# A change to a kernel

A Trainium2 kernel in Tile for eight cores. Each change is traced through the code before it is run; then its result is given, and at the end why.

## The inputs

From the reference program:

~~~python
kernel_name = 'mk_conv_attn_hybrid_d2_conv_nchw128_bec5f7'
~~~

The reference program's inputs, by name, type and shape, before any split over the cores:

~~~text
x: bfloat16 [32, 128, 32, 32]
L0_conv_weight: bfloat16 [128, 128, 3, 3]
L0_conv_bias: bfloat16 [128]
L1_attn_rx_theta: bfloat16 [8]
L1_attn_ry_theta: bfloat16 [8]
L1_attn_w_comb: bfloat16 [128, 128]
L1_attn_b_comb: bfloat16 [128]
L1_attn_w1: bfloat16 [512, 8]
L1_attn_b1: bfloat16 [512]
L1_attn_w2: bfloat16 [128, 512]
L1_attn_b2: bfloat16 [128]
L1_attn_g1: bfloat16 [128]
L1_attn_beta1: bfloat16 [128]
L1_attn_g2: bfloat16 [128]
L1_attn_beta2: bfloat16 [128]
L1_ffn_router_w: bfloat16 [128, 8]
L1_ffn_router_b: bfloat16 [8]
L1_ffn_expert_w: bfloat16 [8, 128, 128]
L1_ffn_expert_b: bfloat16 [8, 128]
~~~

## The kernel

This version passes the check below.

~~~python
import math
import concourse.bass as bass
import concourse.tile as tile
from concourse import mybir
from concourse.libnrt import PhysicalAddress, get_dma_mask_from_physical, logical_to_physical_core_id
from concourse.masks import make_identity
F32 = mybir.dt.float32
BF = mybir.dt.bfloat16
I32 = mybir.dt.int32
ALU = mybir.AluOpType
AF = mybir.ActivationFunctionType
AX = mybir.AxisListType
TWO_PI = 2.0 * math.pi
MAGIC = 1.5 * 2.0 ** 23
NIMG = 4
SIN_SLOT = 18
BG_PE = 1.5
def input_shard_spec():
    return {"x": (("core_a", "core_b", "hbm"), None, None, None)}
class K:
    def __init__(self, tc, ins, pools):
        self.tc, self.nc, self.ins = tc, tc.nc, ins
        self.cp, self.wp, self.pp = pools
    def ps(self, shape, dt, name):
        return self.pp.tile(shape, dt, name=name, tag="mm", bufs=2)
    def sb(self, shape, dt, name, bufs=1):
        return self.wp.tile(shape, dt, name=name, tag=name, bufs=bufs)
    def setup(self):
        nc, cp, ins = self.nc, self.cp, self.ins
        self.x_sb = []
        for i in range(NIMG):
            self.x_sb.append(cp.tile([128, 1024], BF, name=f"x{i}"))
        wn = self.sb([128, 128, 9], BF, "big", 2)
        nc.sync.dma_start(out=self.x_sb[0][:], in_=ins["x"][0].rearrange("c h w -> c (h w)"))
        nc.scalar.dma_start(out=wn[:], in_=ins["L0_conv_weight"].rearrange("f c h w -> f c (h w)"))
        def bcast(eng, key, n=128):
            t = cp.tile([128, n], BF, name="b_" + key)
            eng.dma_start(out=t[:], in_=ins[key][:].partition_broadcast(128))
            return t
        rx = bcast(nc.scalar, "L1_attn_rx_theta", 8)
        self.convb = bcast(nc.sync, "L0_conv_bias")
        ry = cp.tile([8, 1], BF, name="ry")
        nc.sync.dma_start(out=ry[:], in_=ins["L1_attn_ry_theta"][:].unsqueeze(1))
        for i in range(1, NIMG):
            nc.sync.dma_start(out=self.x_sb[i][:], in_=ins["x"][i].rearrange("c h w -> c (h w)"))
        self.ident = cp.tile([128, 128], BF, name="ident")
        make_identity(nc, self.ident[:])
        self.gavg = cp.tile([128, 128], F32, name="gavg")
        nc.gpsimd.memset(self.gavg[:], 0.25)
        g3 = self.gavg[:].rearrange("p (a b) -> p a b", b=4)
        nc.gpsimd.affine_select(out=g3, in_=g3, compare_op=ALU.is_ge, fill=0.0, base=0,
                                pattern=[[-4, 32], [0, 4]], channel_multiplier=1)
        nc.gpsimd.affine_select(out=g3, in_=g3, compare_op=ALU.is_ge, fill=0.0, base=3,
                                pattern=[[4, 32], [0, 4]], channel_multiplier=-1)
        self.xpad = cp.tile([128, 3, 34, 32], BF, name="xpad")
        xp = self.xpad
        nc.vector.memset(xp[:, :, 0:1, :], 0.0)
        nc.vector.memset(xp[:, :, 33:34, :], 0.0)
        nc.vector.memset(xp[:, 0, :, 0:1], 0.0)
        nc.vector.memset(xp[:, 2, :, 31:32], 0.0)
        iv = cp.tile([128, 1], mybir.dt.int32, name="iv")
        nc.gpsimd.iota(iv[:], pattern=[[0, 1]], base=0, channel_multiplier=1)
        self.wt = cp.tile([128, 9, 128], BF, name="wt")
        for k0, n in ((0, 8), (8, 1)):
            p = self.ps([128, n, 128], BF, "wtp")
            for k in range(n):
                nc.tensor.transpose(p[:, k, :], wn[:, :, k0 + k], self.ident[:])
            nc.vector.tensor_copy(self.wt[:, k0:k0 + n, :], p[:])
        self.hmask = cp.tile([128, 4], F32, name="hmask")
        nc.vector.tensor_single_scalar(out=iv[:], in_=iv[:], scalar=3, op=ALU.arith_shift_right)
        nc.vector.tensor_single_scalar(out=iv[:], in_=iv[:], scalar=3, op=ALU.bitwise_and)
        fv = cp.tile([128, 1], F32, name="fv")
        nc.vector.tensor_copy(fv[:], iv[:])
        for m in range(4):
            nc.vector.tensor_single_scalar(out=self.hmask[:, m:m + 1], in_=fv[:], scalar=float(m), op=ALU.is_equal)
        self.mhalf = cp.tile([128, 8], F32, name="mhalf")
        nc.gpsimd.memset(self.mhalf[:], -0.5)
        self.ones = cp.tile([1, 128], BF, name="ones")
        nc.gpsimd.memset(self.ones[:], 1.0)
        self.thc = cp.tile([128, 8], F32, name="thc")
        nc.vector.tensor_scalar(out=self.thc[:], in0=rx[:], scalar1=1.0 / TWO_PI, scalar2=0.25,
                                op0=ALU.mult, op1=ALU.add)
        self.cry = cp.tile([8, 1], F32, name="cry")
        nc.vector.tensor_scalar(out=self.cry[:], in0=ry[:], scalar1=1.0 / TWO_PI, scalar2=0.25,
                                op0=ALU.mult, op1=ALU.add)
        rk = cp.tile([8, 1], F32, name="rk")
        self.sin_turns(self.cry[:], self.cry[:], rk[:])
        self.qaug = []
        for i in range(2):
            t = cp.tile([128, 8, 17, 16], BF, name=f"qaug{i}")
            nc.gpsimd.memset(t[:], 0.0)
            nc.gpsimd.memset(t[:, :, :, 8:9], 1.0)
            self.qaug.append(t)
        self.X = [cp.tile([128, 28, 4, 128], BF, name=f"X{i}") for i in range(2)]
        self.T = cp.tile([128, 28, 4, 128], BF, name="T")
        self.D = cp.tile([128, 8, 4, 128], BF, name="D")
    def setup2(self):
        nc, cp, ins = self.nc, self.cp, self.ins
        def bcast(key, n=128):
            t = cp.tile([128, n], BF, name="b_" + key)
            nc.gpsimd.dma_start(out=t[:], in_=ins[key][:].partition_broadcast(128))
            return t
        wc = cp.tile([128, 128], BF, name="wc")
        nc.gpsimd.dma_start(out=wc[:], in_=ins["L1_attn_w_comb"][:, :])
        w2n = self.sb([128, 512], BF, "big", 2)
        nc.gpsimd.dma_start(out=w2n[:], in_=ins["L1_attn_w2"][:, :])
        w1n = cp.tile([128, 4, 8], BF, name="w1n")
        nc.gpsimd.dma_start(out=w1n[:], in_=ins["L1_attn_w1"].rearrange("(k p) q -> p k q", p=128))
        b1n = cp.tile([128, 4], BF, name="b1n")
        with nc.allow_non_contiguous_dma(reason="512 element bias"):
            nc.gpsimd.dma_start(out=b1n[:], in_=ins["L1_attn_b1"].rearrange("(k p) -> p k", p=128))
        def row(key):
            t = cp.tile([1, 128], BF, name="r_" + key)
            nc.gpsimd.dma_start(out=t[:], in_=ins[key][:].unsqueeze(0))
            return t
        self.bcomb = row("L1_attn_b_comb")
        self.g1 = bcast("L1_attn_g1")
        self.be1 = bcast("L1_attn_beta1")
        b2 = bcast("L1_attn_b2")
        self.g2 = bcast("L1_attn_g2")
        self.be2 = bcast("L1_attn_beta2")
        self.rb = bcast("L1_ffn_router_b", 8)
        self.rw = cp.tile([128, 8], BF, name="rw")
        nc.gpsimd.dma_start(out=self.rw[:], in_=ins["L1_ffn_router_w"][:, :])
        self.ew = cp.tile([128, 8, 128], BF, name="ew")
        nc.gpsimd.dma_start(out=self.ew[:], in_=ins["L1_ffn_expert_w"].rearrange("e d c -> d e c"))
        self.eb = cp.tile([8, 128], BF, name="eb")
        nc.gpsimd.dma_start(out=self.eb[:], in_=ins["L1_ffn_expert_b"][:, :])
        yield 8
        self.b1 = cp.tile([128, 4], F32, name="b1")
        nc.vector.tensor_copy(self.b1[:], b1n[:])
        p = self.ps([128, 5, 128], BF, "wp5")
        nc.tensor.transpose(p[:, 0, :], wc[:], self.ident[:])
        for k in range(4):
            nc.tensor.transpose(p[:, 1 + k, :], w2n[:, k * 128:(k + 1) * 128], self.ident[:])
        self.w5 = cp.tile([128, 5, 128], BF, name="w5")
        nc.vector.tensor_copy(self.w5[:], p[:])
        self.be1b = cp.tile([128, 128], F32, name="be1b")
        nc.vector.tensor_tensor(out=self.be1b[:], in0=self.be1[:], in1=b2[:], op=ALU.add)
        self.g1z = cp.tile([128, 8], F32, name="g1z")
        nc.vector.tensor_scalar(out=self.g1z[:], in0=self.g1[:, 0:8], scalar1=1.0 / TWO_PI, scalar2=None, op0=ALU.mult)
        self.be1z = cp.tile([128, 8], F32, name="be1z")
        nc.vector.tensor_scalar(out=self.be1z[:], in0=self.be1[:, 0:8], scalar1=1.0 / TWO_PI, scalar2=0.25,
                                op0=ALU.mult, op1=ALU.add)
        yield 0
        p = self.ps([128, 4, 128], BF, "wp1")
        for k in range(4):
            nc.tensor.transpose(p[0:8, k, :], w1n[:, k, :], self.ident[:])
        self.w1t = cp.tile([8, 4, 128], BF, name="w1t")
        nc.vector.tensor_scalar(out=self.w1t[:], in0=p[0:8], scalar1=self.cry[0:8, :], scalar2=None, op0=ALU.mult)
    def sin_turns(self, out, v, k):
        self.turns(v, k)
        self.nc.scalar.activation(out, k, AF.Sin, scale=-TWO_PI)
    def turns(self, v, k):
        nc = self.nc
        nc.vector.tensor_scalar(out=k, in0=v, scalar1=MAGIC, scalar2=None, op0=ALU.add)
        nc.vector.scalar_tensor_tensor(out=k, in0=k, scalar=MAGIC, in1=v, op0=ALU.subtract, op1=ALU.subtract)
    def rstd(self, out, var, eps=None):
        g = self.nc.gpsimd
        if eps is None:
            g.tensor_scalar(out=out, in0=var, scalar1=1e-5, scalar2=None, op0=ALU.add)
        else:
            g.tensor_tensor(out=out, in0=var, in1=eps, op=ALU.add)
        g.tensor_tensor(out=out, in0=out, in1=self.mhalf[:, 0:out.shape[1]] if len(out.shape) == 2 else
                        self.mhalf[:, 0:out.shape[1]].unsqueeze(2), op=ALU.pow)
    def ln_new(self, nm, n=8):
        return (self.sb([128, n, 2], F32, "mv_" + nm, 3), self.sb([128, n, 1], F32, "rs_" + nm, 3),
                self.sb([128, n, 6], F32, f"st{n}", 2))
    def ln_stats(self, L, src, ts):
        nc = self.nc
        mv, rs, st = L
        for t in ts:
            nc.vector.bn_stats(out=st[:, t, :], in_=src[:, t, :])
        for t in ts:
            nc.vector.bn_aggr(out=mv[:, t, :], in_=st[:, t, :])
    def ln_apply(self, eng, dst, src, L, ts=range(8)):
        mv, rs, _ = L
        for t in ts:
            eng.tensor_scalar(out=dst[:, t, :], in0=src[:, t, :], scalar1=mv[:, t, 0:1], scalar2=rs[:, t, :],
                              op0=ALU.subtract, op1=ALU.mult)
    def pe(self, cost):
        while self.budget <= 0:
            yield 0
        self.budget -= cost
    def sin_slot(self):
        while self.slot < SIN_SLOT:
            yield 0
    def pre(self, i, S):
        nc = self.nc
        x = self.x_sb[i]
        st = self.sb([128, 2, 6], F32, "gst", 2)
        for h in range(2):
            nc.vector.bn_stats(out=st[:, h, :], in_=x[:, h * 512:(h + 1) * 512])
        gm = self.sb([128, 2], F32, "gm", 2)
        nc.vector.bn_aggr(out=gm[:], in_=st[:])
        tmp = self.sb([128, 1], F32, "gtmp", 2)
        nc.vector.tensor_mul(tmp[:], gm[:, 0:1], gm[:, 0:1])
        nc.vector.tensor_add(gm[:, 1:2], gm[:, 1:2], tmp[:])
        yield 0
        yield from self.pe(0.1)
        gp = self.ps([128, 2], F32, "gps")
        nc.tensor.matmul(gp[:], lhsT=self.gavg[:], rhs=gm[:], start=True, stop=True)
        gg = self.sb([128, 2], F32, "gg", 2)
        nc.vector.tensor_copy(gg[:], gp[:])
        var = self.sb([128, 1], F32, "gvar", 2)
        nc.vector.tensor_mul(var[:], gg[:, 0:1], gg[:, 0:1])
        nc.vector.tensor_sub(var[:], gg[:, 1:2], var[:])
        rs = self.sb([128, 1], F32, "grs", 2)
        self.rstd(rs[:], var[:])
        yield 1
        xp = self.xpad
        x3 = x[:].rearrange("c (h w) -> c h w", w=32)
        for dst, src in ((xp[:, 1, 1:33, :], x3), (xp[:, 0, 1:33, 1:32], x3[:, :, 0:31]),
                         (xp[:, 2, 1:33, 0:31], x3[:, :, 1:32])):
            nc.vector.tensor_scalar(out=dst, in0=src, scalar1=gg[:, 0:1], scalar2=rs[:],
                                    op0=ALU.subtract, op1=ALU.mult)
        while self.img < i - 1:
            yield 0
        t1 = self.sb([128, 8, 128], F32, "t1", 4)
        L = self.ln_new("a")
        yield 0
        for tq in range(4):
            yield from self.pe(1.32)
            p = self.ps([128, 2, 128], F32, "cps")
            for tt in range(2):
                t = tq * 2 + tt
                r0 = 4 * t
                for k in range(9):
                    di, dj = divmod(k, 3)
                    nc.tensor.matmul(p[:, tt, :], lhsT=xp[:, dj, r0 + di:r0 + di + 4, :].rearrange("c a b -> c (a b)"),
                                     rhs=self.wt[:, k, :], start=k == 0, stop=False)
                nc.tensor.matmul(p[:, tt, :], lhsT=x[:, t * 128:(t + 1) * 128], rhs=self.ident[:],
                                 start=False, stop=True)
            nc.vector.tensor_tensor(out=t1[:, tq * 2:tq * 2 + 2, :], in0=p[:],
                                    in1=self.convb[:].unsqueeze(1).to_broadcast([128, 2, 128]), op=ALU.add)
            self.ln_stats(L, t1, range(tq * 2, tq * 2 + 2))
            yield 0
        self.rstd(L[1][:], L[0][:, :, 1:2])
        yield 1
        c = self.sb([128, 8, 128], F32, "cang", 1)
        kk = self.sb([128, 128, 8], F32, "kk", 1)
        c4 = c[:].rearrange("p t (h d) -> p (t h) d", d=8)
        for hf in range(2):
            sl = slice(hf * 64, hf * 64 + 64)
            self.ln_apply(nc.vector, c, t1, L, range(hf * 4, hf * 4 + 4))
            nc.vector.scalar_tensor_tensor(out=c4[:, sl], in0=c4[:, sl], scalar=1.0 / TWO_PI,
                                           in1=self.thc[:].unsqueeze(1).to_broadcast([128, 64, 8]),
                                           op0=ALU.mult, op1=ALU.add)
            self.turns(c4[:, sl], kk[:, sl])
            yield 0
        yield from self.sin_slot()
        for hf in range(2 if i == 0 else 1):
            sl = slice(hf * 64, hf * 64 + 64) if i == 0 else slice(0, 128)
            nc.scalar.activation(c4[:, sl], kk[:, sl], AF.Sin, scale=-TWO_PI)
        yield 0
        qd = self.sb([128, 8, 16, 8], BF, "qd", 1)
        qa = self.qaug[i % 2]
        g = nc.vector if i == 0 else nc.gpsimd
        for hf in range(2):
            sl = slice(hf * 64, hf * 64 + 64)
            q4 = qd[:].rearrange("p t h d -> p (t h) d")[:, sl]
            ch = c4[:, sl]
            D, Fm, H = kk[:, sl, 0:4], kk[:, sl, 4:6], kk[:, sl, 6:8]
            cv = ch.rearrange("p n (a b) -> p n a b", b=2)
            g.tensor_mul(D, cv[:, :, :, 0], cv[:, :, :, 1])
            dv = D.rearrange("p n (a b) -> p n a b", b=2)
            g.tensor_mul(Fm, dv[:, :, :, 0], dv[:, :, :, 1])
            g.tensor_mul(H[:, :, 0], D[:, :, 1], Fm[:, :, 1])
            g.tensor_mul(q4[:, :, 0], H[:, :, 0], ch[:, :, 1])
            g.tensor_copy(q4[:, :, 1], D[:, :, 0])
            g.tensor_mul(q4[:, :, 2], D[:, :, 0], ch[:, :, 2])
            g.tensor_copy(q4[:, :, 3], Fm[:, :, 0])
            g.tensor_mul(q4[:, :, 4], Fm[:, :, 0], ch[:, :, 4])
            g.tensor_mul(H[:, :, 1], Fm[:, :, 0], D[:, :, 2])
            g.tensor_copy(q4[:, :, 5], H[:, :, 1])
            g.tensor_mul(q4[:, :, 6], H[:, :, 1], ch[:, :, 6])
            g.tensor_mul(q4[:, :, 7], Fm[:, :, 0], Fm[:, :, 1])
            yield 0 if i == 0 else 2
        yield from self.pe(0.55)
        p = self.ps([128, 8, 128], BF, "qtp")
        for t in range(8):
            nc.tensor.transpose(p[:, t, :], qd[:, t, :, :].rearrange("p h d -> p (h d)"), self.ident[:])
        qT = self.sb([128, 1024], BF, "qT", 2)
        nc.vector.tensor_copy(qT[:], p[:].rearrange("p t c -> p (t c)"))
        nc.gpsimd.tensor_copy(qa[:, :, 0:16, 0:8], qd[:])
        S.update(t1=t1, L=L, qa=qa, qT=qT)
    def mask_q(self, S, m):
        q = self.sb([128, 1024], BF, "qTm", 2)
        self.nc.vector.tensor_scalar(out=q[:], in0=S["qT"][:], scalar1=self.hmask[:, m:m + 1], scalar2=None,
                                     op0=ALU.mult)
        S["qm", m] = q
    def scores(self, S, m, chunk, dst):
        nc = self.nc
        qT, qTm = S["qT"], S["qm", m]
        s2 = [self.pp.tile([128, 2, 512], F32, name="S", tag="S", bufs=3) for _ in range(2)]
        segs = []
        for n, (j, r, _) in enumerate(chunk):
            if segs and segs[-1][0] == j and segs[-1][1] + segs[-1][2] == r:
                segs[-1][2] += 1
            else:
                segs.append([j, r, 1, n])
        for j, r, w, n in segs:
            for g in range(4):
                nc.tensor.matmul(s2[g // 2][:, g % 2, n * 128:(n + w) * 128],
                                 lhsT=qTm[32 * g:32 * g + 32, j * 128:(j + 1) * 128],
                                 rhs=qT[32 * g:32 * g + 32, r * 128:(r + w) * 128], start=True, stop=True)
        b0, nb = chunk[0][2], len(chunk)
        for gp in range(2):
            out = dst[:, b0:b0 + nb, 2 * gp:2 * gp + 2, :].rearrange("p b g t -> p g b t")
            nc.scalar.activation(out, s2[gp][:, :, :nb * 128].rearrange("p g (b t) -> p g b t", t=128), AF.Exp,
                                 scale=1.0 / math.sqrt(8.0))
    def attn(self, S, i, m, pump, nxt):
        nc = self.nc
        par = (4 * i + m) % 2
        X, D, T = self.X[par], self.D, self.T
        idx = {}
        for j in range(8):
            for r in range(j + 1, 8):
                idx[(j, r)] = len(idx)
        blocks = [(j, r, n) for (j, r), n in idx.items()]
        done = 0
        for c in range(7):
            ch = blocks[4 * c:4 * c + 4]
            self.scores(S, m, ch, X)
            done += 4
            for j in range(7):
                b0, b1 = idx[(j, j + 1)], idx[(j, 7)] + 1
                if done - 4 < b1 <= done:
                    nc.sync.dma_start_transpose(out=T[:, b0:b1].rearrange("p b g t -> p (b g) t"),
                                                in_=X[:, b0:b1].rearrange("p b g t -> p (b g t)"))
            if c == 5:
                nxt()
            pump()
        for c in range(2):
            ch = [(j, j, j) for j in range(4 * c, 4 * c + 4)]
            self.scores(S, m, ch, D)
            if c == 1:
                self.av_items(S, m, X, D, T, idx)
            pump()
    def av_items(self, S, m, X, D, T, idx):
        nc = self.nc
        qa = S["qa"][:].rearrange("p t h c -> p t (h c)")
        cu = {}
        def quarter(q):
            av = self.ps([128, 2, 128], F32, "av")
            for tt in range(2):
                t = q * 2 + tt
                for r in range(8):
                    for g in range(4):
                        if r < t:
                            rhs = X[:, idx[(r, t)], g, :]
                        elif r == t:
                            rhs = D[:, t, g, :]
                        else:
                            rhs = T[:, idx[(t, r)], g, :]
                        h = 4 * g + m
                        nc.tensor.matmul(av[32 * g:32 * g + 32, tt, :], lhsT=qa[:, r, h * 16:h * 16 + 32], rhs=rhs,
                                         start=(r == 0 and tt == 0), stop=(r == 7 and tt == 1),
                                         tile_position=(0, 32 * g), skip_group_check=True)
            if q == 0:
                cu[0] = self.sb([128, 8, 128], BF, "cu", 1)
            nc.vector.tensor_copy(cu[0][:, q * 2:q * 2 + 2, :], av[:])
        def norm():
            yield from self.pe(0.55)
            if m == 0:
                S["ctx"] = self.sb([128, 8, 16, 8], BF, "ctx", 2)
            p = self.ps([128, 8, 128], BF, "ctp")
            for t in range(8):
                nc.tensor.transpose(p[:, t, :], cu[0][:, t, :], self.ident[:])
            pv = p[:].rearrange("p t (g c) -> p t g c", g=4)
            rc = self.sb([128, 8, 4], F32, "rc", 2)
            nc.vector.reciprocal(rc[:], pv[:, :, :, 8])
            cv = S["ctx"][:].rearrange("p t (g m) d -> p t g m d", m=4)
            nc.vector.tensor_tensor(out=cv[:, :, :, m, :], in0=pv[:, :, :, 0:8],
                                    in1=rc[:].unsqueeze(3).to_broadcast([128, 8, 4, 8]), op=ALU.mult)
            S["done"] = S.get("done", 0) + 1
        def run():
            for q in range(4):
                quarter(q)
                if q < 3:
                    yield 0
            self.bg.add(norm(), front=True)
        self.avq.append(run())
    def post(self, i, S, prev, hf, emit):
        nc = self.nc
        V, G = nc.vector, nc.gpsimd
        t0 = 4 * hf
        sl = slice(t0, t0 + 4)
        R = range(4)
        def bc(v, w=128):
            return v[:, 0:w].unsqueeze(1).to_broadcast([128, 4, w])
        def tile4(dt, name, w=128, tag=None):
            return self.wp.tile([128, 4, w], dt, name=name, tag=tag or name, bufs=2)
        while S.get("done", 0) < 4 or prev.get("mid", 2) < hf + 1:
            yield 0
        t1 = S["t1"][:, sl, :]
        ctx = S["ctx"]
        mv0, rs0, _ = S["L"]
        ep = tile4(F32, "ep", 1)
        sd = tile4(F32, "sd", 1)
        G.tensor_scalar(out=ep[:], in0=mv0[:, sl, 1:2], scalar1=1e-5, scalar2=None, op0=ALU.add)
        G.tensor_tensor(out=sd[:], in0=ep[:], in1=rs0[:, sl, :], op=ALU.mult)
        G.tensor_scalar(out=ep[:], in0=ep[:], scalar1=1e-5, scalar2=None, op0=ALU.mult)
        yield from self.pe(0.3)
        p = self.ps([128, 4, 128], BF, "ctT")
        for t in R:
            nc.tensor.transpose(p[:, t, :], ctx[:, t0 + t].rearrange("p h d -> p (h d)"), self.ident[:])
        cT = tile4(BF, "pa")
        V.tensor_copy(cT[:], p[:])
        yield 0
        y = tile4(F32, "y")
        L = self.ln_new("b", 4)
        yield from self.pe(0.55)
        p = self.ps([128, 4, 128], F32, "aop")
        for t in R:
            nc.tensor.matmul(p[:, t, :], lhsT=cT[:, t, :], rhs=self.w5[:, 0, :], start=True, stop=False)
            nc.tensor.matmul(p[:, t, :], lhsT=self.ones[:], rhs=self.bcomb[:], start=False, stop=True)
        for t in R:
            V.scalar_tensor_tensor(out=y[:, t, :], in0=p[:, t, :], scalar=sd[:, t, :], in1=t1[:, t, :],
                                   op0=ALU.mult, op1=ALU.add)
        self.ln_stats(L, y, R)
        self.rstd(L[1][:], L[0][:, :, 1:2], ep[:])
        yield 1
        x1 = y
        self.ln_apply(V, x1, y, L, R)
        zf = tile4(F32, "zf", 8)
        zk = tile4(F32, "zk", 8)
        V.tensor_tensor(out=zf[:], in0=x1[:, :, 0:8], in1=bc(self.g1z, 8), op=ALU.mult)
        V.tensor_tensor(out=zf[:], in0=zf[:], in1=bc(self.be1z, 8), op=ALU.add)
        self.turns(zf[:], zk[:])
        G.tensor_tensor(out=x1[:], in0=x1[:], in1=bc(self.g1), op=ALU.mult)
        G.tensor_tensor(out=x1[:], in0=x1[:], in1=bc(self.be1b), op=ALU.add)
        G.tensor_tensor(out=t1, in0=t1, in1=bc(self.be2), op=ALU.add)
        yield 0
        yield from self.sin_slot()
        zb = tile4(BF, "zb", 8)
        nc.scalar.activation(zb[:], zk[:], AF.Sin, scale=-TWO_PI)
        yield 0
        yield from self.pe(0.3)
        p = self.ps([128, 4, 128], BF, "zT")
        for t in R:
            nc.tensor.transpose(p[0:8, t, :], zb[:, t, :], self.ident[:])
        zT = self.sb([8, 4, 128], BF, "row8", 2)
        V.tensor_copy(zT[:], p[0:8])
        yield 0
        h = self.sb([128, 4, 4, 128], BF, "h", 2)
        for k in range(4):
            yield from self.pe(0.3)
            p = self.ps([128, 4, 128], F32, "hps")
            nc.tensor.matmul(p[:].rearrange("p a b -> p (a b)"), lhsT=self.w1t[:, k, :],
                             rhs=zT[:].rearrange("p a b -> p (a b)"), start=True, stop=True)
            V.tensor_scalar(out=h[:, k], in0=p[:], scalar1=self.b1[:, k:k + 1], scalar2=0.0, op0=ALU.add, op1=ALU.max)
        yield 0
        L = self.ln_new("c", 4)
        yield from self.pe(1.1)
        p = self.ps([128, 4, 128], F32, "fps")
        for t in R:
            for k in range(4):
                nc.tensor.matmul(p[:, t, :], lhsT=h[:, k, t, :], rhs=self.w5[:, 1 + k, :], start=k == 0, stop=k == 3)
        V.tensor_tensor(out=x1[:], in0=p[:], in1=x1[:], op=ALU.add)
        self.ln_stats(L, x1, R)
        self.rstd(L[1][:], L[0][:, :, 1:2])
        yield 1
        self.ln_apply(V, x1, x1, L, R)
        G.tensor_tensor(out=x1[:], in0=x1[:], in1=bc(self.g2), op=ALU.mult)
        yield 1
        L = self.ln_new("d", 4)
        V.tensor_tensor(out=t1, in0=t1, in1=x1[:], op=ALU.add)
        self.ln_stats(L, t1, R)
        self.rstd(L[1][:], L[0][:, :, 1:2])
        t2b = tile4(BF, "t2b")
        G.tensor_copy(t2b[:], t1)
        yield 1
        xm = tile4(BF, "pa")
        self.ln_apply(V, xm, t1, L, R)
        yield 0
        yield from self.pe(0.3)
        p = self.ps([128, 4, 128], BF, "xmT")
        for t in R:
            nc.tensor.transpose(p[:, t, :], xm[:, t, :], self.ident[:])
        S["mid"] = hf + 1
        xmT = tile4(BF, "xmTs")
        V.tensor_copy(xmT[:], p[:])
        yield 0
        yield from self.pe(0.1)
        p = self.ps([128, 4, 8], F32, "lg")
        for t in R:
            nc.tensor.matmul(p[:, t, :], lhsT=xmT[:, t, :], rhs=self.rw[:], start=True, stop=True)
        lg = tile4(F32, "lgs", 8)
        mx = tile4(F32, "mx", 8)
        msk = tile4(F32, "msk", 8)
        V.tensor_tensor(out=lg[:], in0=p[:], in1=bc(self.rb, 8), op=ALU.add)
        for t in R:
            V.max(out=mx[:, t, :], in_=lg[:, t, :])
        V.tensor_tensor(out=msk[:], in0=lg[:], in1=mx[:, :, 1:2].to_broadcast([128, 4, 8]), op=ALU.is_ge)
        V.tensor_tensor(out=lg[:], in0=lg[:], in1=mx[:, :, 0:1].to_broadcast([128, 4, 8]), op=ALU.subtract)
        yield 1
        nc.scalar.activation(lg[:], lg[:], AF.Exp)
        yield 0
        V.tensor_mul(lg[:], lg[:], msk[:])
        sm = tile4(F32, "sm", 1)
        V.reduce_sum(out=sm[:, :, 0], in_=lg[:], axis=AX.X)
        V.reciprocal(sm[:], sm[:])
        gt = tile4(BF, "gt", 8)
        V.tensor_tensor(out=gt[:], in0=lg[:], in1=sm[:].to_broadcast([128, 4, 8]), op=ALU.mult)
        yield 0
        yield from self.pe(0.3)
        p = self.ps([128, 4, 128], BF, "gT")
        for t in R:
            nc.tensor.transpose(p[0:8, t, :], gt[:, t, :], self.ident[:])
        gT = self.sb([8, 512], BF, "gTs", 2)
        V.tensor_copy(gT[:], p[0:8].rearrange("p a b -> p (a b)"))
        gd = self.dp.tile([8, 512], BF, name="gd", tag="gd", bufs=4)
        G.dma_start(out=gd[:], in_=gT[:])
        xg = self.sb([128, 8, 512], BF, "big", 2)
        G.dma_start(out=xg[:], in_=gd[:].partition_broadcast(128))
        yield 4
        xv = xmT[:].rearrange("p a b -> p (a b)")
        for e in range(8):
            (V if e % 2 == 0 else G).tensor_mul(xg[:, e, :], xv, xg[:, e, :])
        yield 1
        ob = self.x_sb[i]
        for qt in range(2):
            yield from self.pe(1.3)
            p = self.ps([128, 256], F32, "ops")
            c0 = qt * 256
            for e in range(8):
                nc.tensor.matmul(p[:], lhsT=self.ew[:, e, :], rhs=xg[:, e, c0:c0 + 256], start=e == 0, stop=False)
            nc.tensor.matmul(p[:], lhsT=self.eb[:], rhs=gT[:, c0:c0 + 256], start=False, stop=False)
            for t in range(2):
                nc.tensor.matmul(p[:, t * 128:(t + 1) * 128], lhsT=t2b[:, qt * 2 + t, :],
                                 rhs=self.ident[:], start=False, stop=t == 1)
            V.tensor_copy(ob[:, hf * 512 + c0:hf * 512 + c0 + 256], p[:])
            yield 0
        S["posted"] = hf + 1
        emit(i, ob, hf)
class Pump:
    def __init__(self):
        self.gens = []
    def add(self, gen, front=False):
        self.gens.insert(0 if front else len(self.gens), [gen, 0])
    def __call__(self):
        for it in list(self.gens):
            if it[1] > 0:
                it[1] -= 1
                continue
            try:
                it[1] = next(it[0])
            except StopIteration:
                self.gens.remove(it)
    def drain(self):
        while self.gens:
            self()
def body(tc, ins, finish):
    with tc.sbuf_pool(name="const", bufs=1) as cp, tc.sbuf_pool(name="work", bufs=1) as wp, \
            tc.psum_pool(name="psum", bufs=1) as pp, \
            tc.tile_pool(name="dram", bufs=2, space=bass.MemoryType.DRAM) as dp:
        k = K(tc, ins, (cp, wp, pp))
        k.dp = dp
        k.avq = []
        S = [{} for _ in range(NIMG)]
        ET = mybir.EngineType
        with tc.manual_schedule(engines={ET.PE, ET.Activation, ET.DVE, ET.Pool, ET.SP}):
            k.setup()
            bg = k.bg = Pump()
            k.slot, k.img, k.budget = 99, 0, 1e9
            bg.add(k.pre(0, S[0]))
            bg.drain()
            k.mask_q(S[0], 0)
            def keep(i, ob, hf):
                pass
            def pump():
                if k.avq and (k.slot % 9 in (8, 1, 3, 5) or k.slot >= 99):
                    if next(k.avq[0], None) is None:
                        k.avq.pop(0)
                    k.budget = min(k.budget, 0.0)
                else:
                    k.budget = min(k.budget + BG_PE, BG_PE)
                bg()
                k.slot += 1
            def nxt(i, m):
                if m < 3:
                    k.mask_q(S[i], m + 1)
                elif i + 1 < NIMG:
                    n = 0
                    while "qT" not in S[i + 1]:
                        n += 1
                        k.budget = 9.9
                        bg()
                    if n:
                        print("late", i, n)
                    k.mask_q(S[i + 1], 0)
            k.budget = 0
            for i in range(NIMG):
                k.slot, k.img = 0, i
                if i == 0:
                    bg.add(k.setup2())
                if i == 0:
                    bg.add(k.pre(1, S[1]))
                if i > 0:
                    for hf in range(2):
                        bg.add(k.post(i - 1, S[i - 1], S[i - 2] if i > 1 else {}, hf, keep))
                for m in range(4):
                    if m == 3 and i + 2 < NIMG:
                        bg.add(k.pre(i + 2, S[i + 2]))
                    k.attn(S[i], i, m, pump, lambda: nxt(i, m))
            k.slot = 99
            print("left", len(bg.gens))
            def drain():
                while k.avq or bg.gens:
                    k.budget = 1e9
                    pump()
            def last(on_half):
                def done(i, ob, hf):
                    on_half(hf, ob)
                for hf in range(2):
                    bg.add(k.post(NIMG - 1, S[NIMG - 1], S[NIMG - 2], hf, done))
                drain()
            drain()
            finish(k, k.x_sb, last)
def gather(tc, out, k, obs, last):
    nc = tc.nc
    ov = out.rearrange("(r i) c h w -> i c r (h w)", i=NIMG)
    X = [x[:].rearrange("p b g t -> p (b g t)") for x in k.X]
    n = NIMG - 1
    def land(i):
        return X[i // 2][:, (i % 2) * 7168:(i % 2) * 7168 + 7168].rearrange("c (r f) -> c r f", f=1024)
    def send(cc, arm, pieces):
        rank = arm.logical % 8
        root = logical_to_physical_core_id(arm.logical - rank, arm.node_id_4)
        if rank == 0:
            if not cc.started:
                cc.wait_entry_barrier(synchronizes=[land(i) for i in range(NIMG)])
            total = sum(get_dma_mask_from_physical(logical_to_physical_core_id(arm.logical + r, arm.node_id_4), root)
                        .bit_count() for r in range(1, 8))
            for sem, i, c0, w in pieces:
                cc.wait_inc(sem, total, acquire=[land(i)[:, :, c0:c0 + w]])
            return
        pa = PhysicalAddress.from_phys(root)
        mask = get_dma_mask_from_physical(arm.pa.phys, root)
        for sem, i, c0, w in pieces:
            cc.remote_dma(land(i)[:, rank - 1, c0:c0 + w], obs[i][:, c0:c0 + w], remote_sem=sem,
                          pid=pa.pnc, routing_id=pa.rid, dma_engine_mask=mask)
    with tc.collective(replica_groups=[list(range(8))], shared_outs=[x[:] for x in k.X] + [k.T[:]], sems=n + 2) as cc:
        cc.started = False
        for arm in tc.SwitchCoreId([mybir.EngineType.Pool]):
            send(cc, arm, [(cc.sems[i], i, 0, 1024) for i in range(n)])
        cc.started = True
        for i in range(n):
            nc.sync.dma_start(out=ov[i][:, 1:8, :], in_=land(i))
            nc.sync.dma_start(out=ov[i][:, 0, :], in_=obs[i][:])
        def on_half(hf, ob):
            c0 = hf * 512
            for arm in tc.SwitchCoreId([mybir.EngineType.Pool]):
                send(cc, arm, [(cc.sems[n + hf], n, c0, 512)])
            nc.sync.dma_start(out=ov[n][:, 1:8, c0:c0 + 512], in_=land(n)[:, :, c0:c0 + 512])
            nc.sync.dma_start(out=ov[n][:, 0, c0:c0 + 512], in_=ob[:, c0:c0 + 512])
        last(on_half)
def kernel(tc, ins, outs):
    body(tc, ins, lambda k, obs, last: gather(tc, outs[0], k, obs, last))
~~~

## The check

Each version is built for the chip and then run in the instruction-level simulator with its race detector on. The run must end, and the outputs must be finite and agree with the reference within bounds. A version can fail by a data race, a semaphore race, a deadlock, NaN or inf, wrong values, a read of memory that it has not written, or a refusal by the build. The simulator fills memory that was never written with NaN and refuses most reads of bytes that still belong to an earlier tile. Tile gives a tile its slot at its first write; tiles of one tag take their slots in the order in which the code first writes them, while other ready work may be reordered; a deadlock over slots is found when the kernel is built.

## Change 1, to the kernel above

~~~diff
--- before.py
+++ after.py
@@ -85,6 +85,8 @@
                                 op0=ALU.mult, op1=ALU.add)
         rk = cp.tile([8, 1], F32, name="rk")
         self.sin_turns(self.cry[:], self.cry[:], rk[:])
+        self.eps5 = cp.tile([128, 1], F32, name="eps5")
+        nc.gpsimd.memset(self.eps5[:], 1e-5)
         self.qaug = []
         for i in range(2):
             t = cp.tile([128, 8, 17, 16], BF, name=f"qaug{i}")
@@ -183,7 +185,7 @@
             yield 0
         self.budget -= cost
     def sin_slot(self):
-        while self.slot < SIN_SLOT:
+        while self.slot < SIN_SLOT and self.img < NIMG - 1:
             yield 0
     def pre(self, i, S):
         nc = self.nc
@@ -387,12 +389,51 @@
         t0 = 4 * hf
         sl = slice(t0, t0 + 4)
         R = range(4)
+        tl = i == NIMG - 1
+        turn = [0]
+        def ps(shape, dt, name):
+            turn[0] += 1
+            if tl and turn[0] % 2:
+                return self.pp.tile(shape, dt, name=name, tag="S", bufs=3)
+            return self.ps(shape, dt, name)
+        def copy(out, in_):
+            if tl:
+                nc.scalar.copy(out, in_)
+            else:
+                V.tensor_copy(out, in_)
+        def norm(L, dst, src, eps=None):
+            mv, rs, _ = L
+            if not tl:
+                self.rstd(rs[:], mv[:, :, 1:2], eps)
+                yield 1
+                self.ln_apply(V, dst, src, L, R)
+                return
+            if eps is None:
+                nc.scalar.activation(rs[:], mv[:, :, 1:2], AF.Ln, bias=self.eps5[:])
+            else:
+                V.tensor_tensor(out=rs[:], in0=mv[:, :, 1:2], in1=eps, op=ALU.add)
+                nc.scalar.activation(rs[:], rs[:], AF.Ln)
+            nc.scalar.activation(rs[:], rs[:], AF.Exp, scale=-0.5)
+            nb = tile4(F32, "nb", 1)
+            V.scalar_tensor_tensor(out=nb[:], in0=mv[:, :, 0:1], scalar=-1.0, in1=rs[:], op0=ALU.mult, op1=ALU.mult)
+            yield 0
+            for t in R:
+                if t % 2:
+                    nc.scalar.activation(dst[:, t, :], src[:, t, :], AF.Identity, scale=rs[:, t, :], bias=nb[:, t, :])
+                else:
+                    self.ln_apply(V, dst, src, L, [t])
         def bc(v, w=128):
             return v[:, 0:w].unsqueeze(1).to_broadcast([128, 4, w])
         def tile4(dt, name, w=128, tag=None):
             return self.wp.tile([128, 4, w], dt, name=name, tag=tag or name, bufs=2)
         while S.get("done", 0) < 4 or prev.get("mid", 2) < hf + 1:
             yield 0
+        if tl and hf == 0:
+            self.sel = self.D[0:8, :, 0, :]
+            G.memset(self.sel, 1.0)
+            for sg in (1, -1):
+                G.affine_select(out=self.sel, in_=self.sel, compare_op=ALU.is_ge, fill=0.0, base=0,
+                                pattern=[[-sg, 8], [0, 128]], channel_multiplier=sg)
         t1 = S["t1"][:, sl, :]
         ctx = S["ctx"]
         mv0, rs0, _ = S["L"]
@@ -402,16 +443,16 @@
         G.tensor_tensor(out=sd[:], in0=ep[:], in1=rs0[:, sl, :], op=ALU.mult)
         G.tensor_scalar(out=ep[:], in0=ep[:], scalar1=1e-5, scalar2=None, op0=ALU.mult)
         yield from self.pe(0.3)
-        p = self.ps([128, 4, 128], BF, "ctT")
+        p = ps([128, 4, 128], BF, "ctT")
         for t in R:
             nc.tensor.transpose(p[:, t, :], ctx[:, t0 + t].rearrange("p h d -> p (h d)"), self.ident[:])
         cT = tile4(BF, "pa")
-        V.tensor_copy(cT[:], p[:])
+        copy(cT[:], p[:])
         yield 0
         y = tile4(F32, "y")
         L = self.ln_new("b", 4)
         yield from self.pe(0.55)
-        p = self.ps([128, 4, 128], F32, "aop")
+        p = ps([128, 4, 128], F32, "aop")
         for t in R:
             nc.tensor.matmul(p[:, t, :], lhsT=cT[:, t, :], rhs=self.w5[:, 0, :], start=True, stop=False)
             nc.tensor.matmul(p[:, t, :], lhsT=self.ones[:], rhs=self.bcomb[:], start=False, stop=True)
@@ -419,10 +460,8 @@
             V.scalar_tensor_tensor(out=y[:, t, :], in0=p[:, t, :], scalar=sd[:, t, :], in1=t1[:, t, :],
                                    op0=ALU.mult, op1=ALU.add)
         self.ln_stats(L, y, R)
-        self.rstd(L[1][:], L[0][:, :, 1:2], ep[:])
-        yield 1
         x1 = y
-        self.ln_apply(V, x1, y, L, R)
+        yield from norm(L, x1, y, ep[:])
         zf = tile4(F32, "zf", 8)
         zk = tile4(F32, "zk", 8)
         V.tensor_tensor(out=zf[:], in0=x1[:, :, 0:8], in1=bc(self.g1z, 8), op=ALU.mult)
@@ -437,53 +476,53 @@
         nc.scalar.activation(zb[:], zk[:], AF.Sin, scale=-TWO_PI)
         yield 0
         yield from self.pe(0.3)
-        p = self.ps([128, 4, 128], BF, "zT")
+        p = ps([128, 4, 128], BF, "zT")
         for t in R:
             nc.tensor.transpose(p[0:8, t, :], zb[:, t, :], self.ident[:])
         zT = self.sb([8, 4, 128], BF, "row8", 2)
-        V.tensor_copy(zT[:], p[0:8])
+        copy(zT[:], p[0:8])
         yield 0
         h = self.sb([128, 4, 4, 128], BF, "h", 2)
         for k in range(4):
             yield from self.pe(0.3)
-            p = self.ps([128, 4, 128], F32, "hps")
+            p = ps([128, 4, 128], F32, "hps")
             nc.tensor.matmul(p[:].rearrange("p a b -> p (a b)"), lhsT=self.w1t[:, k, :],
                              rhs=zT[:].rearrange("p a b -> p (a b)"), start=True, stop=True)
-            V.tensor_scalar(out=h[:, k], in0=p[:], scalar1=self.b1[:, k:k + 1], scalar2=0.0, op0=ALU.add, op1=ALU.max)
+            if tl and k % 2 == 0:
+                nc.scalar.activation(h[:, k], p[:], AF.Relu, bias=self.b1[:, k:k + 1])
+            else:
+                V.tensor_scalar(out=h[:, k], in0=p[:], scalar1=self.b1[:, k:k + 1], scalar2=0.0, op0=ALU.add,
+                                op1=ALU.max)
         yield 0
         L = self.ln_new("c", 4)
         yield from self.pe(1.1)
-        p = self.ps([128, 4, 128], F32, "fps")
+        p = ps([128, 4, 128], F32, "fps")
         for t in R:
             for k in range(4):
                 nc.tensor.matmul(p[:, t, :], lhsT=h[:, k, t, :], rhs=self.w5[:, 1 + k, :], start=k == 0, stop=k == 3)
         V.tensor_tensor(out=x1[:], in0=p[:], in1=x1[:], op=ALU.add)
         self.ln_stats(L, x1, R)
-        self.rstd(L[1][:], L[0][:, :, 1:2])
-        yield 1
-        self.ln_apply(V, x1, x1, L, R)
-        G.tensor_tensor(out=x1[:], in0=x1[:], in1=bc(self.g2), op=ALU.mult)
+        yield from norm(L, x1, x1)
+        (V if tl and hf else G).tensor_tensor(out=x1[:], in0=x1[:], in1=bc(self.g2), op=ALU.mult)
         yield 1
         L = self.ln_new("d", 4)
         V.tensor_tensor(out=t1, in0=t1, in1=x1[:], op=ALU.add)
         self.ln_stats(L, t1, R)
-        self.rstd(L[1][:], L[0][:, :, 1:2])
         t2b = tile4(BF, "t2b")
+        xm = tile4(BF, "pa")
+        yield from norm(L, xm, t1)
         G.tensor_copy(t2b[:], t1)
-        yield 1
-        xm = tile4(BF, "pa")
-        self.ln_apply(V, xm, t1, L, R)
         yield 0
         yield from self.pe(0.3)
-        p = self.ps([128, 4, 128], BF, "xmT")
+        p = ps([128, 4, 128], BF, "xmT")
         for t in R:
             nc.tensor.transpose(p[:, t, :], xm[:, t, :], self.ident[:])
         S["mid"] = hf + 1
         xmT = tile4(BF, "xmTs")
-        V.tensor_copy(xmT[:], p[:])
+        copy(xmT[:], p[:])
         yield 0
         yield from self.pe(0.1)
-        p = self.ps([128, 4, 8], F32, "lg")
+        p = ps([128, 4, 8], F32, "lg")
         for t in R:
             nc.tensor.matmul(p[:, t, :], lhsT=xmT[:, t, :], rhs=self.rw[:], start=True, stop=True)
         lg = tile4(F32, "lgs", 8)
@@ -505,24 +544,37 @@
         V.tensor_tensor(out=gt[:], in0=lg[:], in1=sm[:].to_broadcast([128, 4, 8]), op=ALU.mult)
         yield 0
         yield from self.pe(0.3)
-        p = self.ps([128, 4, 128], BF, "gT")
+        p = ps([128, 4, 128], BF, "gT")
         for t in R:
             nc.tensor.transpose(p[0:8, t, :], gt[:, t, :], self.ident[:])
         gT = self.sb([8, 512], BF, "gTs", 2)
-        V.tensor_copy(gT[:], p[0:8].rearrange("p a b -> p (a b)"))
-        gd = self.dp.tile([8, 512], BF, name="gd", tag="gd", bufs=4)
-        G.dma_start(out=gd[:], in_=gT[:])
+        copy(gT[:], p[0:8].rearrange("p a b -> p (a b)"))
         xg = self.sb([128, 8, 512], BF, "big", 2)
-        G.dma_start(out=xg[:], in_=gd[:].partition_broadcast(128))
-        yield 4
         xv = xmT[:].rearrange("p a b -> p (a b)")
-        for e in range(8):
-            (V if e % 2 == 0 else G).tensor_mul(xg[:, e, :], xv, xg[:, e, :])
-        yield 1
+        if tl:
+            yield 0
+            for e in range(8):
+                p = ps([128, 512], F32, "gate")
+                nc.tensor.matmul(p[:], lhsT=self.sel[:, e, :], rhs=gT[:], start=True, stop=True)
+                if e % 8 in (1, 3, 6):
+                    nc.scalar.copy(xg[:, e, :], p[:])
+                    G.tensor_mul(xg[:, e, :], xv, xg[:, e, :])
+                else:
+                    V.tensor_tensor(out=xg[:, e, :], in0=p[:], in1=xv, op=ALU.mult)
+                if e % 4 == 3:
+                    yield 0
+        else:
+            gd = self.dp.tile([8, 512], BF, name="gd", tag="gd", bufs=4)
+            G.dma_start(out=gd[:], in_=gT[:])
+            G.dma_start(out=xg[:], in_=gd[:].partition_broadcast(128))
+            yield 4
+            for e in range(8):
+                (V if e % 2 == 0 else G).tensor_mul(xg[:, e, :], xv, xg[:, e, :])
+            yield 1
         ob = self.x_sb[i]
         for qt in range(2):
             yield from self.pe(1.3)
-            p = self.ps([128, 256], F32, "ops")
+            p = ps([128, 256], F32, "ops")
             c0 = qt * 256
             for e in range(8):
                 nc.tensor.matmul(p[:], lhsT=self.ew[:, e, :], rhs=xg[:, e, c0:c0 + 256], start=e == 0, stop=False)
@@ -530,7 +582,7 @@
             for t in range(2):
                 nc.tensor.matmul(p[:, t * 128:(t + 1) * 128], lhsT=t2b[:, qt * 2 + t, :],
                                  rhs=self.ident[:], start=False, stop=t == 1)
-            V.tensor_copy(ob[:, hf * 512 + c0:hf * 512 + c0 + 256], p[:])
+            (copy if qt else V.tensor_copy)(ob[:, hf * 512 + c0:hf * 512 + c0 + 256], p[:])
             yield 0
         S["posted"] = hf + 1
         emit(i, ob, hf)
@@ -606,17 +658,18 @@
                     k.attn(S[i], i, m, pump, lambda: nxt(i, m))
             k.slot = 99
             print("left", len(bg.gens))
-            def drain():
-                while k.avq or bg.gens:
+            halves = []
+            for hf in range(2):
+                bg.add(k.post(NIMG - 1, S[NIMG - 1], S[NIMG - 2], hf, lambda i, ob, hf: halves.append(hf)))
+            def drain(until):
+                while not until():
                     k.budget = 1e9
                     pump()
+            drain(lambda: S[NIMG - 2].get("posted") == 2)
             def last(on_half):
-                def done(i, ob, hf):
-                    on_half(hf, ob)
                 for hf in range(2):
-                    bg.add(k.post(NIMG - 1, S[NIMG - 1], S[NIMG - 2], hf, done))
-                drain()
-            drain()
+                    drain(lambda: hf in halves)
+                    on_half(hf, k.x_sb[NIMG - 1])
             finish(k, k.x_sb, last)
 def gather(tc, out, k, obs, last):
     nc = tc.nc
~~~

### Trace

1. Hunks in order.
 - `eps5` [128,1] F32 in `const`, memset by GpSimd.
 - `sin_slot` stops waiting when `img` is 3.
 - `post`: helpers `ps` (alternates tags "S"/"mm" when `tl`), `copy`, `norm` (new tag "nb", bufs 2), and `self.sel` laid over `self.D[0:8, :, 0, :]`.
 - ctT, aop, zT, hps, fps, xmT, lg, gT and ops take `ps`; several evacuations move to ScalarE; the layernorms go through `norm`; the `t2b` copy moves after it.
 - The gate broadcast in `tl` becomes eight matmuls with `sel`; the DRAM bounce stays for the other images.
 - `body`: the posts of image 3 are added before the drain; the drain stops at `S[2]["posted"] == 2`; `on_half` is called outside the generator.

2. Does the shorter drain leave attention work that reads `k.X` or `k.T` after the collective takes them as `shared_outs`? This decides everything: `land(2)` and `land(3)` lie in X[1], and m=3 of image 3 has par=(12+3)%2=1. `run()` for m=3 is appended at the last chunk. The last pump has slot 35, 35%9=8, so quarter 0 is issued there; quarters 1 to 3 remain when `k.slot = 99`. If both posts of image 2 had finished by then, the drain would make no pump. Count needed.

3. Image 3, quarter pumps at slot%9 in 8,1,3,5 set `budget` to at most 0. Image 2's last quarter is at slot 5, its `norm` runs at slot 6, and post(2) can start there at the earliest.
 - hf0: ctT at 6, aop at 7 with `yield 1`, apply at 9, Sin at 10, zT at 11, blocked at 12, four hps at 13, blocked at 14, fps at 15.
 - Then apply at 17, "d" at 19, xm at 21, xmT at 22, lg at 24, Exp at 26, gt at 27, gT and DMA at 29 with `yield 4`, gate multiplies at 34 with `yield 1`, skip at 35.
 - hf1: second hps at 16, fps at 18, xmT at 25, lg at 27, gT at 31 with `yield 4`, count 0 at 35.
 Neither has done "ops". Any lag from post(1) only makes this later.

4. Drain pumps. Pumps 1, 2 and 3 issue quarters 1, 2 and 3; `k.budget = min(k.budget, 0.0)` blocks `pe(1.3)` of both ops. Pump 3 pops `avq`. Pump 4 has budget 1.5: `norm` takes 0.55, hf0 issues ops 0 and the rest is blocked. Pump 5: hf0 ops 1. Pump 6: hf0 posted=1. posted=2 follows once hf1 has issued both its ops. So every reader of X and T is issued before `finish`; the quarter pumps themselves deny the budget that ops would need. Closed by `k.budget = min(k.budget, 0.0)`.

5. Does post(3) start too early through `prev.get("mid", 2)`? It first needs `S[3]["done"]` = 4, reached at pump 4; by then S[2]["mid"] is 2 (set at slot 25 above). Both halves come past the guard with "pa" and "y" of image 2 already finished.

6. `sel` bytes. D is not in `shared_outs` (X and T are). The last reads of D are in quarter 3 at pump 3; the memset is at pump 4, in hf0, which stands before hf1 in the list. Tile orders the overwrite behind those reads. The two selects keep sg·(p−a) ≥ 0 for sg=1 and −1, so only p=a stays 1. `sel[:, e, :]` is [8,128], `gT` is [8,512], and the product is row e of the gates on 128 partitions: 512 fp32, one 2 KiB bank. Correct in value, and written before its first read.

7. PSUM. "S" tiles are 4 KiB, three slots, 6 banks; "mm" 2 banks; total 8, unchanged. Smaller tiles fit in either. Each `p` is written and read with no yield between, gates included, so no slot is held across generators. The scores are all traced before post(3). No slot cycle.

8. SBUF slots. Does interleaving two halves starve a two-slot tag? "nb" has one live tile per half, read right after `yield 0`, so two. "pa": cT dies at aop; xm gets its slot at its first write, inside `norm` after the yield, so creating it earlier changes nothing. "big", "gTs", "xmTs", "t2b" have one live per half; image 2's readers in ops are traced before image 3 writes its own tiles of these tags. "mv"/"rs" have three slots. No cycle.

9. SBUF space, 32-byte rounding. `const`: setup 121504 and setup2 7168, total 128672. `work`: big 16384, t1 16384, cang and kk 8192, qd 2048, qT and qTm 8192, cu 2048, ctx 4096, h 8192, y 4096, the five 2048-byte tags (pa, row8, t2b, xmTs, gTs) 10240, the small ones 3872; total 83744. Sum 212416. New: eps5 32, nb 2×32, so 212512. The Trainium skill's SBUF page gives about 208 KiB usable, 212992. It fits, with 480 bytes left.

10. Operands. Is ScalarE or VectorE given something illegal? `AF.Ln` with `bias=self.eps5[:]`: fp32 [128,1], written in setup. `AF.Identity` with `scale=rs[:, t, :]` and `bias=nb[:, t, :]`: [128,1] per-partition operands, as the ScalarE page allows. Relu has b1 as bias and max(x+b,0) as value. `G.tensor_mul(xg, xv, xg)` is SBUF only, with PSUM first copied by `nc.scalar.copy`. The VectorE gate product has one PSUM input. ScalarE reads bf16 PSUM, which the PSUM page permits.

11. Values. exp(−0.5·ln(var+eps)) is rstd; nb=−mean·rs, so x·rs+nb equals (x−mean)·rs. With `eps=ep[:]` the sum uses ep, as before. In-place c works element by element. `t2b` is copied later, but `t1` is not altered between, so it holds the same values. Gates pass through a 1.0 matmul unchanged, so only fp rounding moves.

12. `sin_slot` at `img` 3: only post's zb waits there. `turns` wrote zk before, so dropping the wait moves issue time only.

13. Tail and semaphores. `halves` gets hf at the end of each post; `drain(lambda: hf in halves)` is run inside its own loop trip, so the late binding is harmless. `on_half(0)` then `on_half(1)` use sems n and n+1 once each, as before. On rank 0, Pool waits for peers; peers wait for nothing of rank 0 beyond the entry barrier, so no cycle. Half 0's send reads columns 0:512 of `x_sb[3]`, both ops pieces of which precede `emit`. Post(3) touches no X or T.

14. Weighing. The riskiest change is ending the drain while `avq` could still read X[1]; the counted pumps show `avq` empty at pump 3 and posted=2 only later, closed by the zero budget on quarter pumps. Second is the overlay on D, closed by its place after quarter 3. The SBUF margin of 480 bytes is thin but positive. No fault found; the forecast is a pass.

Verdict before the run: it passes the check (chance of passing: 86 in 100).

### Result

The version passed the check.

## Why change 1 passed

A near version was refused by the build:

~~~text
ValueError: Not enough space for pool "work" with 81.84375 kb per partition, max_allocated=0 in MemoryType.SB. There was 80.15625 kb per partition left
Pool allocated at kernel.py:673
~~~

From that version to this one:

~~~diff
--- before.py
+++ after.py
@@ -88,9 +88,4 @@
         self.eps5 = cp.tile([128, 1], F32, name="eps5")
         nc.gpsimd.memset(self.eps5[:], 1e-5)
-        self.sel = cp.tile([8, 8, 128], BF, name="sel")
-        nc.gpsimd.memset(self.sel[:], 1.0)
-        for base, sg in ((0, 1), (0, -1)):
-            nc.gpsimd.affine_select(out=self.sel[:], in_=self.sel[:], compare_op=ALU.is_ge, fill=0.0, base=base,
-                                    pattern=[[-sg, 8], [0, 128]], channel_multiplier=sg)
         self.qaug = []
         for i in range(2):
@@ -434,4 +429,10 @@
         while S.get("done", 0) < 4 or prev.get("mid", 2) < hf + 1:
             yield 0
+        if tl and hf == 0:
+            self.sel = self.D[0:8, :, 0, :]
+            G.memset(self.sel, 1.0)
+            for sg in (1, -1):
+                G.affine_select(out=self.sel, in_=self.sel, compare_op=ALU.is_ge, fill=0.0, base=0,
+                                pattern=[[-sg, 8], [0, 128]], channel_multiplier=sg)
         t1 = S["t1"][:, sl, :]
         ctx = S["ctx"]
~~~

The tightest place is SBUF, and the rule comes from the message: the build refuses a pool that needs more bytes per partition than are left. The near version put `self.sel = cp.tile([8, 8, 128], BF, name="sel")` in the const pool. That costs 8·128·2 = 2048 bytes on every partition, although only eight are used. Pool "work" then asked for 81.84375 kb, 83808 bytes, against 80.15625 kb, 82080 bytes: 1728 too many.

The passing line is `self.sel = self.D[0:8, :, 0, :]`, which takes no new space. The 2048 bytes return, 84128 are left, and "work" fits with 320 to spare, even with `eps5` and the new `nb` tag.

The overlay is sound because D is free by then. The guard `S.get("done", 0) < 4` holds image 3's post until its last `norm`, which is queued only after the four quarters that read D have been issued, so Tile orders the memset behind those reads. D is not among the `shared_outs` either.

X and T are, so `finish` must not come before image 3's attention reads are issued. The shorter drain ends on `"posted"`, by when `k.avq` is already empty, as the counted pumps show.

The trace in hindsight. The forecast was right. Step 9 decided it for space and steps 2 to 4 for the collective.

Step 9 is false in "with 480 bytes left". Its work sum, 83744 plus 64, is 83808, exactly the message's figure. But the message leaves 82080 beside `sel`, so 84128 without it, and the margin is 320. Step 14 repeats the false figure in "The SBUF margin of 480 bytes". The limit it took from "about 208 KiB", 212992, is 160 above the 212832 that its const sum and the message give together.

Step 13 is false in "Pool waits for peers" where it means their sends: `cc.wait_inc` executes nothing by default, and later accesses to the buffers in `acquire=` wait, here the sync DMAs out of `land(...)`.

The result settles the doubts about D, slots and operands for this check; a chip is not run.

To carry over. When a change adds a constant tile to a kernel whose pools nearly fill SBUF, add up the bytes per partition, counting a few-partition tile at full cost. If it is laid over an old buffer instead, check that the buffer's last read is issued before the overwrite.
